# A change to a kernel

A Trainium2 kernel in Tile for eight cores. Each change is traced through the code before it is run; then its result is given, and at the end why.

## The inputs

From the reference program:

~~~python
kernel_name = 'mk_adaln_d1_jaxref_r8_e8062f'
~~~

The reference program's inputs, by name, type and shape, before any split over the cores:

~~~text
L0_attn_src: bfloat16 [4, 1024, 128]
L0_attn_ln1_g: bfloat16 [128]
L0_attn_ln1_b: bfloat16 [128]
L0_attn_ln2_g: bfloat16 [128]
L0_attn_ln2_b: bfloat16 [128]
L0_attn_W1: bfloat16 [128, 512]
L0_attn_b1: bfloat16 [512]
L0_attn_W2: bfloat16 [512, 128]
L0_attn_b2: bfloat16 [128]
L0_ffn_gate_w: bfloat16 [8, 128]
L0_ffn_w1: bfloat16 [8, 512, 128]
L0_ffn_b1: bfloat16 [8, 512]
L0_ffn_w2: bfloat16 [8, 128, 512]
L0_ffn_b2: bfloat16 [8, 128]
L0_ffn_sw1: bfloat16 [512, 128]
L0_ffn_sb1: bfloat16 [512]
L0_ffn_sw2: bfloat16 [128, 512]
L0_ffn_sb2: bfloat16 [128]
L0_c: bfloat16 [4, 128]
L0_wmod: bfloat16 [128, 768]
~~~

## The kernel

This version passes the check below.

~~~python
import numpy as np
import ml_dtypes
from concourse import bass, mybir
from concourse.libnrt import (
    PhysicalAddress,
    get_dma_mask_from_physical,
    logical_to_physical_core_id,
)
BF = mybir.dt.bfloat16
F32 = mybir.dt.float32
I32 = mybir.dt.int32
ACT = mybir.ActivationFunctionType
OP = mybir.AluOpType
AX = mybir.AxisListType
ET = mybir.EngineType
def input_shard_spec():
    return {
        "L0_attn_src": (("core_a", "core_b"), None, None),
        "L0_c": (("core_a", "core_b"), None),
    }
def _consts():
    ident = np.eye(128, dtype=np.float32)
    a = np.arange(128)[:, None]
    b = np.arange(64)[None, :]
    band = ((b <= a) & (a <= b + 64)).astype(np.float32)
    perm = np.zeros((2, 128, 128), np.float32)
    nsum = np.zeros((2, 128, 128), np.float32)
    for t in range(2):
        for gg in range(2):
            for r in range(32):
                perm[t, 32 * (2 * t + gg) + r, 64 * gg + r] = 1.0
            for i in range(4):
                head = 4 * (2 * t + gg) + i
                nsum[t, 8 * head : 8 * head + 8, 64 * gg + 32 + i] = -1.0
    mean = np.eye(128, dtype=np.float32)
    mean[127, :] = -1.0
    mean[:, 127] = 0.0
    wide = np.concatenate([ident, band, -1.0e30 * (1.0 - band), perm[0], perm[1], nsum[0], nsum[1], mean], axis=1)
    r = np.arange(128)
    cols = np.zeros((128, 12), np.float32)
    for gg in range(2):
        for i in range(4):
            q = r - 64 * gg
            cols[:, 4 * gg + i] = ((q >= 8 * i) & (q < 8 * i + 8)) | (q == 32 + i)
    q = r % 64
    cols[:, 8] = q < 32
    cols[:, 9] = (q >= 32) & (q < 36)
    cols[:, 10] = r < 127
    cols[:, 11] = r == 127
    par = np.zeros((2, 128, 10), np.float32)
    for h in range(2):
        t = 64 * np.arange(8)[None, :] + np.arange(128)[:, None]
        ok = (t >= 32) & (t < 544)
        if h == 1:
            ok |= t < 32
        else:
            ok |= t >= 544
        par[h, :, :8] = ok
        par[h, :, 8] = h
        par[h, :, 9] = 1 - h
    wide = np.concatenate([wide.astype(ml_dtypes.bfloat16), cols.view(ml_dtypes.bfloat16)], axis=1)
    return wide, par.reshape(256, 10)
def kernel(tc, ins, outs):
    nc = tc.nc
    V, S, G, T, Y = nc.vector, nc.scalar, nc.gpsimd, nc.tensor, nc.sync
    out = outs[0]
    wide_np, par_np = _consts()
    wide_d = nc.inline_tensor(wide_np, name="k_wide")
    par_d = nc.inline_tensor(par_np, name="k_par")
    x = ins["L0_attn_src"].rearrange("b s d -> (b s) d")
    pid = V.partition_id()
    hb = pid % 2
    with (
        tc.sbuf_pool(name="sb", bufs=1) as sb,
        tc.psum_pool(name="ps", bufs=1) as ps,
    ):
        BUFS = {"big": 2, "hd": 2, "o": 1, "y": 1, "tp0": 1, "tp1": 1}
        def bank(shape, tag, dt=F32):
            return ps.tile(shape, dt, name="ps_" + tag, tag=tag, bufs=BUFS[tag])
        def tp_tile(h, shape):
            return bank(shape, "tp%d" % h, BF)
        xm = sb.tile([128, 4, 128], BF, name="xm")
        xnh = sb.tile([128, 128], BF, name="xnh")
        ones = sb.tile([128, 128], BF, name="ones")
        xa = sb.tile([128, 8, 128], BF, name="xa")
        xh = sb.tile([64, 128], BF, name="xh")
        par2 = sb.tile([128, 2, 10], F32, name="par2")
        par = sb.tile([128, 10], F32, name="par")
        wide = sb.tile([128, 920], BF, name="wide")
        kc = sb.tile([128, 10], F32, name="kc")
        onec = sb.tile([128, 1], BF, name="onec")
        SEL = sb.tile([128, 2, 2, 128], BF, name="SEL")
        ccol = sb.tile([128, 1], BF, name="ccol")
        wmod = sb.tile([128, 768], BF, name="wmod")
        rst = sb.tile([128, 128], BF, name="rst")
        bz = sb.tile([128, 9, 512], BF, name="bz")
        zero = sb.tile([128, 512], BF, name="zero")
        b2a = sb.tile([128, 128], BF, name="b2a")
        b2r = sb.tile([128, 128], BF, name="b2r")
        g2b = sb.tile([128, 2, 128], BF, name="g2b")
        W1 = sb.tile([128, 512], BF, name="W1")
        W2 = sb.tile([128, 4, 128], BF, name="W2")
        w1T = sb.tile([128, 9, 512], BF, name="w1T")
        w2T = sb.tile([128, 4, 9, 128], BF, name="w2T")
        every = sb.tile([128, 7, 2, 2, 128], BF, name="every")
        G.memset(kc[:, 0:1], float(np.exp(-1.0)))
        G.memset(kc[:, 1:2], 1e-5)
        G.memset(kc[:, 2:4], -0.5)
        for k, v in enumerate((1.0, 0.0, 1.0, 0.0, 1.44, 0.09)):
            G.memset(kc[:, 4 + k : 5 + k], v)
        G.memset(onec[:], 1.0)
        G.memset(xnh[:], 0.0)
        for t_ in (b2a, b2r, rst):
            G.memset(t_[:], 0.0)
        V.memset(bz[:], 0.0)
        G.memset(zero[:], 0.0)
        G.memset(ones[:], 1.0)
        G.memset(SEL[:], 0.0)
        S.preload_act_table_set("natural_log_exp_and_others")
        def row(name):
            return ins[name].rearrange("(a d) -> a d", a=1)
        Y.dma_start(out=xa[:], in_=x.rearrange("(i p) d -> p i d", p=128))
        Y.dma_start(out=xh[:], in_=x[480:544, :])
        Y.dma_start(out=par2[:], in_=par_d.rearrange("(h p) n -> p h n", h=2))
        S.dma_start(out=ccol[:], in_=ins["L0_c"].rearrange("a (p o) -> p (a o)", o=1))
        S.dma_start(out=wmod[:], in_=ins["L0_wmod"][:, :])
        S.dma_start(out=wide[:], in_=wide_d[:, :])
        def load_w1(lo, hi):
            src = ins["L0_ffn_sw1"][:, :] if lo == 8 else ins["L0_ffn_w1"][lo:hi].rearrange("e f d -> (e f) d")
            Y.dma_start_transpose(out=w1T[:, lo:hi, :].rearrange("p e f -> p (e f)").unsqueeze(1), in_=src)
        def load_w2(lo, hi):
            src = ins["L0_ffn_sw2"][:, :] if lo == 8 else ins["L0_ffn_w2"][lo:hi].rearrange("e d f -> (e d) f")
            Y.dma_start_transpose(out=w2T[:, :, lo:hi, :].rearrange("p c e d -> p c (e d)"), in_=src)
        load_w1(8, 9)
        load_w1(0, 2)
        Y.dma_start(out=bz[127:128, 8, :], in_=row("L0_ffn_sb1"))
        Y.dma_start(out=bz[127:128, 0:8, :], in_=ins["L0_ffn_b1"].rearrange("(a e) f -> a e f", a=1))
        load_w2(8, 9)
        Y.dma_start(out=g2b[:, 0, :], in_=ins["L0_attn_ln2_g"][:].partition_broadcast(128))
        Y.dma_start(out=g2b[:, 1, :], in_=ins["L0_attn_ln2_b"][:].partition_broadcast(128))
        Y.dma_start(out=b2a[0:8, :], in_=ins["L0_ffn_b2"][:, :])
        Y.dma_start(out=b2a[8:9, :], in_=row("L0_ffn_sb2"))
        Y.dma_start(out=b2r[0:1, :], in_=row("L0_attn_b2"))
        Y.dma_start(out=rst[0:1, :], in_=row("L0_attn_ln1_g"))
        Y.dma_start(out=rst[1:2, :], in_=row("L0_attn_ln1_b"))
        Y.dma_start(out=rst[2:10, :], in_=ins["L0_ffn_gate_w"][:, :])
        Y.dma_start(out=rst[10:14, :], in_=ins["L0_attn_b1"].rearrange("(c p) -> c p", p=128))
        Y.dma_start(out=W1[:], in_=ins["L0_attn_W1"][:, :])
        Y.dma_start(out=W2[:], in_=ins["L0_attn_W2"].rearrange("(c p) d -> p c d", p=128))
        load_w2(0, 2)
        load_w1(2, 8)
        load_w2(2, 8)
        cols = wide[:, 896:920].bitcast(F32)
        mean = wide[:, 768:896]
        ident = wide[:, 0:128]
        band = wide[:, 128:192]
        negb = wide[:, 192:256]
        perm = [wide[:, 256:384], wide[:, 384:512]]
        nsum = [wide[:, 512:640], wide[:, 640:768]]
        def rstd(out_, var):
            S.activation(out=out_, in_=var, func=ACT.Ln, bias=kc[0 : out_.shape[0], 1:2])
            S.activation(out=out_, in_=out_, func=ACT.Exp, scale=-0.5)
        def stats(mv, src, name):
            p = src.shape[0]
            st = sb.tile([128, 6], F32, name=name)
            V.bn_stats(out=st[0:p, :], in_=src)
            V.bn_aggr(out=mv, in_=st[0:p, :])
        th = sb.tile([128, 1], F32, name="th")
        sil = sb.tile([128, 3], BF, name="sil")
        mv1 = sb.tile([128, 5, 2], F32, name="mv1")
        rs1 = sb.tile([128, 5], F32, name="rs1")
        nm1 = sb.tile([128, 5], F32, name="nm1")
        st1 = sb.tile([128, 5, 6], F32, name="st1")
        xn = sb.tile([128, 4, 128], BF, name="xn")
        cs = sb.tile([128, 4], F32, name="cs")
        halo = sb.tile([128, 2, 2], F32, name="halo")
        lim = sb.tile([128, 2], F32, name="lim")
        okb = sb.tile([128, 2], BF, name="okb")
        oki = sb.tile([1, 1], I32, name="oki")
        hT = [sb.tile([128, 320], BF, name="hT%d" % h) for h in range(2)]
        sq = [sb.tile([128, 256], BF, name="sq%d" % h) for h in range(2)]
        rows = sb.tile([128, 2, 128], F32, name="rows")
        arow = sb.tile([128, 2, 128], F32, name="arow")
        G.tensor_tensor(out=th[:], in0=kc[:, 0:1], in1=ccol[:], op=OP.pow)
        def warm(n, w=512, tag="hd"):
            wp = bank([128, 512], tag)
            for _ in range(n):
                T.matmul(wp[:, 0:w], lhsT=zero[:, 0:128], rhs=zero[:, 0:w], start=True, stop=True)
        with tc.manual_schedule(engines={ET.DVE, ET.Activation, ET.PE}):
            V.memset(mv1[:, 4, :], 1.0)
            V.tensor_copy(out=xm[:], in_=xa[:, bass.ds(hb * 4, 4), :])
            V.bn_stats(out=st1[:, 0, :], in_=xm[:, 0, :])
            V.bn_stats(out=st1[:, 1, :], in_=xm[:, 1, :])
            V.tensor_scalar(out=th[:], in0=th[:], scalar1=1.0, scalar2=None, op0=OP.add)
            V.bn_stats(out=st1[0:64, 4, :], in_=xh[:])
            V.reciprocal(out=th[:], in_=th[:])
            V.bn_stats(out=st1[:, 2, :], in_=xm[:, 2, :])
            V.tensor_tensor(out=sil[:, 0:1], in0=ccol[:], in1=th[:], op=OP.mult)
            V.tensor_tensor(out=th[:], in0=ccol[:], in1=th[:], op=OP.mult)
            V.bn_stats(out=st1[:, 3, :], in_=xm[:, 3, :])
            V.tensor_tensor(out=th[:], in0=th[:], in1=sil[:, 0:1], op=OP.subtract)
            V.bn_aggr(out=mv1[:, 0, :], in_=st1[:, 0, :])
            V.bn_aggr(out=mv1[:, 1, :], in_=st1[:, 1, :])
            V.tensor_copy(out=sil[:, 1:2], in_=th[:])
            V.bn_aggr(out=mv1[0:64, 4, :], in_=st1[0:64, 4, :])
            V.bn_aggr(out=mv1[:, 2, :], in_=st1[:, 2, :])
            V.tensor_tensor(out=sil[:, 2:3], in0=th[:], in1=sil[:, 1:2], op=OP.subtract)
            V.bn_aggr(out=mv1[:, 3, :], in_=st1[:, 3, :])
            rstd(rs1[:], mv1[:, :, 1])
            modp = bank([128, 4], "o")
            for k, src in enumerate((1, 0, 4, 3)):
                for q in range(3):
                    T.matmul(modp[:, k : k + 1], lhsT=wmod[:, 128 * src : 128 * src + 128], rhs=sil[:, q : q + 1], start=(q == 0), stop=(q == 2))
            V.tensor_copy(out=par[:], in_=par2[:, bass.ds(hb, 1), :].rearrange("p a n -> p (a n)"))
            V.scalar_tensor_tensor(out=nm1[:], in0=mv1[:, :, 0], scalar=-1.0, in1=rs1[:], op0=OP.mult, op1=OP.mult)
            V.tensor_scalar(out=xn[:, 0, :], in0=xm[:, 0, :], scalar1=mv1[:, 0, 0:1], scalar2=rs1[:, 0:1], op0=OP.subtract, op1=OP.mult)
            V.tensor_scalar(out=xn[:, 1, :], in0=xm[:, 1, :], scalar1=mv1[:, 1, 0:1], scalar2=rs1[:, 1:2], op0=OP.subtract, op1=OP.mult)
            for i in (2, 3):
                S.activation(out=xn[:, i, :], in_=xm[:, i, :], func=ACT.Identity, scale=rs1[:, i : i + 1], bias=nm1[:, i : i + 1])
            V.tensor_tensor(out=cs[:], in0=modp[:], in1=kc[:, 4:8], op=OP.add)
            V.tensor_scalar(out=xnh[0:64, :], in0=xh[:], scalar1=mv1[0:64, 4, 0:1], scalar2=rs1[0:64, 4:5], op0=OP.subtract, op1=OP.mult)
            V.tensor_tensor(out=lim[:], in0=cs[:, 0:2], in1=cs[:, 0:2], op=OP.mult)
            V.tensor_tensor(out=okb[:], in0=lim[:], in1=kc[:, 8:10], op=OP.is_le)
            Mx = sb.tile([128, 128], BF, name="Mx")
            G.tensor_scalar(out=Mx[:], in0=mean, scalar1=cs[:, 2:3], scalar2=None, op0=OP.mult)
            G.tensor_copy(out=Mx[:, 127:128], in_=cs[:, 3:4])
            for s_ in range(2):
                V.tensor_scalar(out=halo[:, s_, :], in0=cs[:, 0:2], scalar1=par[:, 8 + s_ : 9 + s_], scalar2=None, op0=OP.mult)
            okp = bank([128, 1], "y")
            tp = tp_tile(0, [128, 640])
            tph = tp[:, 512:640]
            for i in range(2):
                T.transpose(tp[:, 128 * i : 128 * i + 128], xn[:, i, :], ident)
            T.transpose(tph, xnh[:], ident)
            T.transpose(tp[:, 256:384], xn[:, 2, :], ident)
            T.matmul(okp[:], lhsT=okb[:, 0:1].to_broadcast([128, 128]), rhs=onec[:], start=True, stop=False)
            T.matmul(okp[:], lhsT=okb[:, 1:2].to_broadcast([128, 128]), rhs=onec[:], start=False, stop=True)
            T.transpose(tp[:, 384:512], xn[:, 3, :], ident)
            warm(2)
            tphs = tph[:, bass.ds(32 - hb * 32, 32)]
            V.tensor_copy(out=oki[:], in_=okp[0:1, :])
            V.tensor_scalar(out=hT[0][:, 32:320], in0=tp[:, 0:288], scalar1=cs[:, 0:1], scalar2=cs[:, 1:2], op0=OP.mult, op1=OP.add)
            V.tensor_scalar(out=hT[0][:, 0:32], in0=tphs, scalar1=halo[:, 0, 0:1], scalar2=halo[:, 0, 1:2], op0=OP.mult, op1=OP.add)
            V.tensor_tensor(out=sq[0][:], in0=hT[0][:, 32:288], in1=hT[0][:, 32:288], op=OP.mult)
            S.activation(out=sq[1][:], in_=tp[:, 256:512], func=ACT.Square, scale=cs[:, 0:1], bias=cs[:, 1:2])
            S.activation(out=hT[1][:, 0:288], in_=tp[:, 224:512], func=ACT.Identity, scale=cs[:, 0:1], bias=cs[:, 1:2])
            ops0 = [bank([128, 320], "big") for _ in range(2)]
            for t in range(2):
                T.matmul(ops0[t][:], lhsT=perm[t], rhs=hT[0][:], start=True, stop=False)
            warm(1, 256)
        def fold(e, tag):
            wp = bank([128, 512], tag)
            T.matmul(wp[:], lhsT=Mx[:], rhs=w1T[:, e, :], start=True, stop=True)
            return wp
        def fold2(e, tag):
            wp = bank([128, 512], tag)
            T.matmul(wp[:], lhsT=ident, rhs=bz[:, e, :], start=True, stop=False)
            T.matmul(wp[:], lhsT=Mx[:], rhs=w1T[:, e, :], start=False, stop=True)
            return wp
        def folded2(e, wp):
            S.copy(out=w1T[:, e, :], in_=wp[:])
        def folded(e, wp):
            V.tensor_tensor(out=w1T[:, e, :], in0=wp[:], in1=bz[:, e, :], op=OP.add)
        okr = nc.values_load(oki[0:1, 0:1], engines=[ET.PE, ET.DVE, ET.Pool], min_val=0, max_val=256)
        with tc.If(okr < 256):
            hm = sb.tile([128, 16], F32, name="hm")
            V.tensor_reduce(out=hm[:], in_=ident.rearrange("p (h d) -> p h d", d=8), axis=AX.X, op=OP.add)
            neg = sb.tile([128, 192], F32, name="neg")
            G.memset(neg[:], 0.0)
            G.affine_select(out=neg[:], in_=neg[:], pattern=[[1, 192]], compare_op=OP.is_ge, fill=-3.0e38, base=0, channel_multiplier=-1)
            G.affine_select(out=neg[:], in_=neg[:], pattern=[[-1, 192]], compare_op=OP.is_ge, fill=-3.0e38, base=64, channel_multiplier=1)
            for h in range(2):
                for i in range(2):
                    mx = sb.tile([128, 16], F32, name="mx", tag="mx", bufs=2)
                    for hd in range(16):
                        hq = sb.tile([128, 128], BF, name="hq", tag="hq", bufs=2)
                        V.tensor_scalar(out=hq[:], in0=hT[h][:, 32 + 128 * i : 160 + 128 * i], scalar1=hm[:, hd : hd + 1], scalar2=None, op0=OP.mult)
                        sc = bank([128, 192], "hd")
                        T.matmul(sc[:], lhsT=hq[:], rhs=hT[h][:, 128 * i : 128 * i + 192], start=True, stop=True)
                        sm = sb.tile([128, 192], F32, name="sm", tag="sm", bufs=2)
                        V.tensor_tensor(out=sm[:], in0=sc[:], in1=neg[:], op=OP.add)
                        V.tensor_reduce(out=mx[:, hd : hd + 1], in_=sm[:], axis=AX.X, op=OP.max)
                    mf = sb.tile([128, 16, 8], BF, name="mf", tag="mf", bufs=2)
                    V.memset(mf[:], 0.0)
                    V.tensor_copy(out=mf[:, :, 0], in_=mx[:])
                    mt = tp_tile(1, [128, 128])
                    T.transpose(mt[:], mf[:].rearrange("p h d -> p (h d)"), ident)
                    V.tensor_copy(out=sq[h][:, 128 * i : 128 * i + 128], in_=mt[:])
        mv2 = [sb.tile([128, 2, 2], F32, name="mv2%d" % h) for h in range(2)]
        KA = [sb.tile([128, 2, 320], BF, name="KA%d" % h) for h in range(2)]
        QR = [sb.tile([128, 2, 256], BF, name="QR%d" % h) for h in range(2)]
        QX = [sb.tile([128, 2, 8, 256], BF, name="QX%d" % h) for h in range(2)]
        VW = [sb.tile([128, 4, 16, 9], BF, name="VW%d" % h) for h in range(2)]
        def keys(h, t, src):
            S.activation(out=KA[h][:, t, :], in_=src[:], func=ACT.Identity, scale=cols[:, 8:9], bias=cols[:, 9:10])
        def expand(h, i):
            if h == 0 and i == 7:
                S.activation(out=QX[h][:, :, i, :], in_=QR[h][:], func=ACT.Identity, scale=cols[:, i : i + 1])
            else:
                V.tensor_scalar(out=QX[h][:, :, i, :], in0=QR[h][:], scalar1=cols[:, i : i + 1], scalar2=None, op0=OP.mult)
        def values_t(h):
            tpv = tp_tile(1 - h, [128, 4, 128])
            for j in range(4):
                T.transpose(tpv[:, j, :], hT[h][:, 64 * j : 64 * j + 128], ident)
            return tpv
        def values(h, tpv):
            V.tensor_copy(out=VW[h][:, :, :, 0:8], in_=tpv[:].rearrange("p j (h d) -> p j h d", d=8))
            G.tensor_copy(out=VW[h][:, :, :, 8], in_=par[:, 4 * h : 4 * h + 4].unsqueeze(2).to_broadcast([128, 4, 16]))
        def score(h, u):
            j, t = divmod(u, 2)
            big = bank([128, 8, 64], "hd" if (h, u) in ((0, 3), (0, 5), (0, 7), (1, 2)) else "big")
            pe_mask = True
            T.matmul(big[:], lhsT=KA[h][:, t, 64 * j : 64 * j + 128], rhs=QX[h][:, t, :, 64 * j : 64 * j + 64], start=True, stop=not pe_mask)
            P2 = sb.tile([128, 8, 64], BF, name="P2", tag="P2", bufs=6)
            if pe_mask:
                T.matmul(big[:], lhsT=ident, rhs=negb.unsqueeze(1).to_broadcast([128, 8, 64]), start=False, stop=True)
                S.activation(out=P2[:], in_=big[:], func=ACT.Exp)
            else:
                P = sb.tile([128, 8, 64], BF, name="P", tag="P", bufs=3)
                S.activation(out=P[:], in_=big[:], func=ACT.Exp)
                V.tensor_tensor(out=P2[:], in0=P[:], in1=band.unsqueeze(1).to_broadcast([128, 8, 64]), op=OP.mult)
            return P2
        def weigh(h, u, P2, oT):
            j, t = divmod(u, 2)
            for i in range(4):
                pr = 4 * t + i
                T.matmul(
                    oT[:, j % 2, pr, :],
                    lhsT=P2[:, 2 * i : 2 * i + 2, :].rearrange("p a q -> p (a q)"),
                    rhs=VW[h][:, j, 2 * pr : 2 * pr + 2, :].rearrange("p a d -> p (a d)"),
                    start=True, stop=True,
                )
        def normalise(h, ti, oT):
            n = normal(h, ti, oT)
            next(n)
            return next(n)
        def normal(h, ti, oT):
            rden = sb.tile([128, 2, 8, 2], F32, name="rden%d%d" % (h, ti))
            att = sb.tile([128, 2, 8, 2, 8], BF, name="att%d%d" % (h, ti))
            o5 = oT[:].rearrange("p w a (b d) -> p w a b d", d=9)
            V.reciprocal(out=rden[:], in_=o5[:, :, :, :, 8])
            yield
            for w in range(2):
                V.tensor_tensor(out=att[:, w], in0=o5[:, w, :, :, 0:8], in1=rden[:, w].unsqueeze(3).to_broadcast([128, 8, 2, 8]), op=OP.mult)
            yield att
        def merge(h, ti, att, y1):
            T.matmul(y1[:, ti, :], lhsT=hT[h][:, 32 + 128 * ti : 160 + 128 * ti], rhs=ident, start=True, stop=False)
            for hp in range(2):
                dst = y1[:, ti, :].rearrange("p (a b d) -> p a b d", b=2, d=8)[:, :, hp, :]
                for w in range(2):
                    T.matmul(dst, lhsT=SEL[:, w, hp, :], rhs=att[:, w, :, hp, :], start=False, stop=(w == 1 and hp == 1))
            if h == 0:
                stats(mv2[h][:, ti, :], y1[:, ti, :], "st2%d%d" % (h, ti))
        def rstd2(out_, mv, name):
            if name.endswith("0"):
                return rstd(out_, mv[:, :, 1])
            ve = sb.tile([128, 2], F32, name=name)
            G.tensor_scalar(out=ve[:], in0=mv[:, :, 1], scalar1=1e-5, scalar2=None, op0=OP.add)
            G.tensor_tensor(out=out_, in0=ve[:], in1=kc[:, 2:4], op=OP.pow)
        acc = [sb.tile([128, 2, 128], F32, name="acc%d" % h) for h in range(2)]
        xT = [sb.tile([128, 256], BF, name="xT%d" % h) for h in range(2)]
        h4T = [sb.tile([128, 256], BF, name="h4T%d" % h) for h in range(2)]
        def chain(h, y1):
            rs2 = sb.tile([128, 2], F32, name="rs2%d" % h)
            rstd2(rs2[:], mv2[h], "ve2%d" % h)
            xn2 = sb.tile([128, 2, 128], BF, name="xn2%d" % h)
            yield
            tp2 = tp_tile(1, [128, 2, 128])
            for i in range(2):
                V.tensor_scalar(out=xn2[:, i, :], in0=y1[:, i, :], scalar1=mv2[h][:, i, 0:1], scalar2=rs2[:, i : i + 1], op0=OP.subtract, op1=OP.mult)
            yield
            for i in range(2):
                T.transpose(tp2[:, i, :], xn2[:, i, :], ident)
            x1T = sb.tile([128, 256], BF, name="x1T%d" % h)
            yield
            V.tensor_scalar(out=x1T[:], in0=tp2[:].rearrange("p i n -> p (i n)"), scalar1=RT[:, 0:1], scalar2=RT[:, 1:2], op0=OP.mult, op1=OP.add)
            f1 = sb.tile([128, 4, 256], BF, name="f1%d" % h)
            yield
            fb = [bank([128, 2, 256], ("hd", "tp1")[c2]) for c2 in range(2)]
            for c in (2, 0, 3, 1):
                T.matmul(fb[c // 2][:, c % 2, :], lhsT=W1[:, 128 * c : 128 * c + 128], rhs=x1T[:], start=True, stop=True)
            yield
            for c in (2, 3):
                S.activation(out=f1[:, c, :], in_=fb[1][:, c % 2, :], func=ACT.Relu, bias=BT[:, c : c + 1])
            for c in (0, 1):
                V.tensor_scalar(out=f1[:, c, :], in0=fb[0][:, c, :], scalar1=BT[:, c : c + 1], scalar2=0.0, op0=OP.add, op1=OP.max)
            yield
            y2 = bank([128, 2, 128], "hd")
            mv3 = sb.tile([128, 2, 2], F32, name="mv3%d" % h)
            st3 = sb.tile([128, 2, 6], F32, name="st3%d" % h)
            rs3 = sb.tile([128, 2], F32, name="rs3%d" % h)
            T.matmul(y2[:], lhsT=ones[:], rhs=b2r[:].unsqueeze(1).to_broadcast([128, 2, 128]), start=True, stop=False)
            for i in range(2):
                T.matmul(y2[:, i, :], lhsT=x1T[:, 128 * i : 128 * i + 128], rhs=ident, start=False, stop=False)
                for c in range(4):
                    T.matmul(y2[:, i, :], lhsT=f1[:, c, 128 * i : 128 * i + 128], rhs=W2[:, c, :], start=False, stop=(i == 1 and c == 3))
            yield
            for i in range(2):
                V.bn_stats(out=st3[:, i, :], in_=y2[:, i, :])
            for i in range(2):
                V.bn_aggr(out=mv3[:, i, :], in_=st3[:, i, :])
            rstd2(rs3[:], mv3, "ve3%d" % h)
            yn = sb.tile([128, 2, 128], F32, name="yn%d" % h)
            mv4 = sb.tile([128, 2, 2], F32, name="mv4%d" % h)
            st4 = sb.tile([128, 2, 6], F32, name="st4%d" % h)
            rs4 = sb.tile([128, 2], F32, name="rs4%d" % h)
            yield
            for i in range(2):
                V.scalar_tensor_tensor(out=yn[:, i, :], in0=y2[:, i, :], scalar=mv3[:, i, 0:1], in1=Grow[:], op0=OP.subtract, op1=OP.mult)
            yield
            for i in range(2):
                V.scalar_tensor_tensor(out=acc[h][:, i, :], in0=yn[:, i, :], scalar=rs3[:, i : i + 1], in1=xB[:, 2 * h + i, :], op0=OP.mult, op1=OP.add)
            for i in range(2):
                V.bn_stats(out=st4[:, i, :], in_=acc[h][:, i, :])
            for i in range(2):
                V.bn_aggr(out=mv4[:, i, :], in_=st4[:, i, :])
            rstd2(rs4[:], mv4, "ve4%d" % h)
            xn4 = sb.tile([128, 2, 128], BF, name="xn4%d" % h)
            yield
            tp4 = tp_tile(1, [128, 2, 128])
            for i in range(2):
                V.tensor_scalar(out=xn4[:, i, :], in0=acc[h][:, i, :], scalar1=mv4[:, i, 0:1], scalar2=rs4[:, i : i + 1], op0=OP.subtract, op1=OP.mult)
            yield
            for i in range(2):
                T.transpose(tp4[:, i, :], xn4[:, i, :], ident)
            yield
            V.tensor_scalar(out=xT[h][:], in0=tp4[:].rearrange("p i n -> p (i n)"), scalar1=cols[:, 10:11], scalar2=cols[:, 11:12], op0=OP.mult, op1=OP.add)
            V.tensor_scalar(out=h4T[h][:], in0=tp4[:].rearrange("p i n -> p (i n)"), scalar1=cs[:, 2:3], scalar2=cs[:, 3:4], op0=OP.mult, op1=OP.add)
        WE = [sb.tile([128, 2, 9], F32, name="we%d" % h) for h in range(2)]
        WET = [sb.tile([128, 2, 128], BF, name="weT%d" % h) for h in range(2)]
        WEB = [sb.tile([128, 2, 128], BF, name="web%d" % h) for h in range(2)]
        for h in range(2):
            G.memset(WEB[h][:], 0.0)
        def gate(h):
            we, weT = WE[h], WET[h]
            gp = bank([128, 2, 8], "tp0")
            for i in range(2):
                T.matmul(gp[:, i, :], lhsT=h4T[h][:, 128 * i : 128 * i + 128], rhs=gwT[:], start=True, stop=True)
            lg = sb.tile([128, 2, 8], F32, name="lg%d" % h)
            m8 = sb.tile([128, 2, 8], F32, name="m8%d" % h)
            ex = sb.tile([128, 2, 8], F32, name="ex%d" % h)
            en = sb.tile([128, 2, 8], F32, name="en%d" % h)
            den = sb.tile([128, 2], F32, name="den%d" % h)
            lr = sb.tile([128, 2, 8], F32, name="lr%d" % h)
            web = WEB[h]
            yield
            V.tensor_copy(out=lg[:], in_=gp[:])
            for i in range(2):
                V.max(out=m8[:, i, :], in_=lg[:, i, :])
            yield
            V.tensor_tensor(out=ex[:], in0=lg[:], in1=m8[:, :, 0:1].to_broadcast([128, 2, 8]), op=OP.subtract)
            S.activation(out=ex[:], in_=ex[:], func=ACT.Tanh, scale=0.5)
            V.memset(m8[:, :, 2:8], 3.0e38)
            for i in range(2):
                V.match_replace(out=lr[:, i, :], in_to_replace=m8[:, i, :], in_values=lg[:, i, :], imm_value=-3.0e38)
            yield
            V.memset(we[:, :, 8:9], 1.0)
            V.tensor_tensor(out=lr[:], in0=lr[:], in1=lg[:], op=OP.not_equal)
            yield
            V.tensor_scalar(out=en[:], in0=ex[:], scalar1=-1.0, scalar2=1.0, op0=OP.mult, op1=OP.add)
            yield
            V.reciprocal(out=en[:], in_=en[:])
            yield
            V.scalar_tensor_tensor(out=ex[:], in0=ex[:], scalar=1.0, in1=en[:], op0=OP.add, op1=OP.mult)
            yield
            V.tensor_reduce(out=den[:], in_=ex[:], axis=AX.X, op=OP.add)
            yield
            V.reciprocal(out=den[:], in_=den[:])
            yield
            V.tensor_tensor(out=ex[:], in0=ex[:], in1=den[:].unsqueeze(2).to_broadcast([128, 2, 8]), op=OP.mult)
            yield
            V.tensor_tensor(out=we[:, :, 0:8], in0=ex[:], in1=lr[:], op=OP.mult)
            V.tensor_copy(out=web[:, :, 0:9], in_=we[:])
            yield
            tpw = tp_tile(0, [128, 2, 128])
            for i in range(2):
                T.transpose(tpw[:, i, :], web[:, i, :], ident)
            yield
            V.tensor_copy(out=weT[:], in_=tpw[:])
        fin = [sb.tile([128, 2, 128], BF, name="fin%d" % h) for h in range(2)]
        order = [0, 1, 2, 8, 3, 4, 5, 6, 7]
        hids, counts = {}, {"y": 0, "h": 0}
        def hidden(h, e, part):
            if h == 0:
                if part == 0:
                    hids[h, e] = sb.tile([128, 4, 256], BF, name="hid", tag="hid", bufs=4)
                hid = hids[h, e]
                hd = bank([128, 2, 256], "big")
                for u in range(2):
                    c = 2 * part + u
                    T.matmul(hd[:, u, :], lhsT=w1T[:, e, 128 * c : 128 * c + 128], rhs=xT[0][:], start=True, stop=True)
                S.activation(out=hid[:, 2 * part : 2 * part + 2, :], in_=hd[:], func=ACT.Gelu)
            else:
                hid = hids[h, e, part] = sb.tile([128, 4, 128], BF, name="hidb", tag="hidb", bufs=8)
                hd = bank([128, 4, 128], ("big", "hd")[counts["h"] // 2 % 2])
                counts["h"] += 1
                for c in range(4):
                    T.matmul(hd[:, c, :], lhsT=w1T[:, e, 128 * c : 128 * c + 128], rhs=xT[1][:, 128 * part : 128 * part + 128], start=True, stop=True)
                S.activation(out=hid[:], in_=hd[:], func=ACT.Gelu)
        yps = {}
        odd = sb.tile([128, 2, 128], F32, name="odd")
        YB = dict(zip(order, ("o", "y", "o", "y", "hd", "o", "y", "tp1", "o")))
        def project(h, e, i):
            if h == 0:
                if i == 0:
                    yps[e] = bank([128, 2, 128], YB[e])
                dst, hid = yps[e][:, i, :], hids[h, e][:, :, 128 * i : 128 * i + 128]
            else:
                yb = bank([128, 128], ("y", "tp1", "o", "tp0")[counts["y"] % 4])
                counts["y"] += 1
                dst, hid = yb[:], hids[h, e, i][:]
            for c in range(4):
                T.matmul(dst, lhsT=hid[:, c, :], rhs=w2T[:, c, e, :], start=(c == 0), stop=(c == 3 and e != 8))
            if e == 8:
                T.matmul(dst, lhsT=WET[h][:, i, :], rhs=b2a[:], start=False, stop=True)
            k = order.index(e)
            w, a = WE[h][:, i, e : e + 1], acc[h][:, i, :]
            def add():
                if h == 0 or (k not in (1, 3) or (i == 1 and k == 3)):
                    V.scalar_tensor_tensor(out=(fin if k == 8 else acc)[h][:, i, :], in0=dst, scalar=w, in1=a, op0=OP.mult, op1=OP.add)
                elif k == 1:
                    V.tensor_scalar(out=odd[:, i, :], in0=dst, scalar1=w, scalar2=None, op0=OP.mult)
                else:
                    V.scalar_tensor_tensor(out=odd[:, i, :], in0=dst, scalar=w, in1=odd[:, i, :], op0=OP.mult, op1=OP.add)
                if h == 1 and k == (4, 2)[i]:
                    V.tensor_tensor(out=a, in0=a, in1=odd[:, i, :], op=OP.add)
            return add
        def y1_tile():
            return bank([128, 2, 128], "hd")
        with tc.manual_schedule(engines={ET.DVE, ET.Activation, ET.PE}):
            for t in range(2):
                T.matmul(ops0[t][:, 32:288], lhsT=nsum[t], rhs=sq[0][:], start=False, stop=True)
            for t in range(2):
                S.copy(out=QR[0][:, t, :], in_=ops0[t][:, 32:288])
            tpvA = values_t(0)
            rowp = bank([128, 2, 128], "y")
            for k, src in enumerate((2, 5)):
                for q in range(3):
                    T.matmul(rowp[:, k, :], lhsT=sil[:, q : q + 1].to_broadcast([128, 128]), rhs=wmod[:, 128 * src : 128 * src + 128], start=(q == 0), stop=(q == 2))
            for t in range(2):
                keys(0, t, ops0[t])
            for i in range(8):
                expand(0, i)
            S.copy(out=rows[:], in_=rowp[:])
            S.activation(out=arow[:], in_=rowp[:], func=ACT.Abs)
            g1 = sb.tile([128, 2, 128], F32, name="g1")
            gbr = sb.tile([128, 128], BF, name="gbr")
            G.tensor_scalar(out=arow[:], in0=arow[:], scalar1=0.25, scalar2=None, op0=OP.max)
            G.tensor_scalar(out=g1[:], in0=rows[:], scalar1=0.0, scalar2=2.0, op0=OP.is_ge, op1=OP.mult)
            G.tensor_scalar(out=g1[:], in0=g1[:], scalar1=-1.0, scalar2=None, op0=OP.add)
            G.tensor_tensor(out=g1[:], in0=g1[:], in1=arow[:], op=OP.mult)
            G.tensor_copy(out=gbr[:], in_=g1[:, 1, :])
            for w in range(2):
                for hp in range(2):
                    G.tensor_copy(out=SEL[64 * hp : 64 * hp + 64, w, hp, 64 * w : 64 * w + 64], in_=wide[64 * hp : 64 * hp + 64, 64 * hp : 64 * hp + 64])
            Grow = sb.tile([128, 128], BF, name="Grow")
            Brow = sb.tile([128, 128], F32, name="Brow")
            G.tensor_tensor(out=Grow[:], in0=g1[:, 0, :], in1=g2b[:, 0, :], op=OP.mult)
            G.tensor_tensor(out=Brow[:], in0=g1[:, 0, :], in1=g2b[:, 1, :], op=OP.mult)
            xB = sb.tile([128, 4, 128], F32, name="xB")
            G.tensor_tensor(out=xB[:], in0=xm[:], in1=Brow[:].unsqueeze(1).to_broadcast([128, 4, 128]), op=OP.add)
            G.tensor_tensor(out=b2a[:], in0=b2a[:], in1=g1[:, 1, :], op=OP.mult)
            for e in (8, 0, 1, 2, 3, 4, 5, 6, 7):
                G.tensor_tensor(out=w2T[:, :, e, :], in0=w2T[:, :, e, :], in1=gbr[:].unsqueeze(1).to_broadcast([128, 4, 128]), op=OP.mult)
            values(0, tpvA)
            w8 = fold(8, "hd")
            w0 = fold(0, "hd")
            p, q = {}, {}
            p[0] = score(0, 0)
            V.tensor_scalar(out=hT[1][:, 288:320], in0=tphs, scalar1=halo[:, 1, 0:1], scalar2=halo[:, 1, 1:2], op0=OP.mult, op1=OP.add)
            p[1] = score(0, 1)
            ops1 = []
            for t in range(2):
                ops1.append(bank([128, 320], ("tp0", "y")[t]))
                T.matmul(ops1[t][:], lhsT=perm[t], rhs=hT[1][:], start=True, stop=False)
                T.matmul(ops1[t][:, 32:288], lhsT=nsum[t], rhs=sq[1][:], start=False, stop=True)
                V.tensor_copy(out=QR[1][:, t, :], in_=ops1[t][:, 32:288])
            folded(8, w8)
            folded(0, w0)
            p[2] = score(0, 2)
            oT0 = bank([128, 2, 8, 18], "o")
            weigh(0, 0, p[0], oT0)
            keys(1, 0, ops1[0])
            p[3] = score(0, 3)
            weigh(0, 1, p[1], oT0)
            tpb = tp_tile(1, [128, 128])
            T.transpose(tpb[:], rst[:], ident)
            RT = sb.tile([128, 2], F32, name="RT")
            BT = sb.tile([128, 4], F32, name="BT")
            gwT = sb.tile([128, 8], BF, name="gwT")
            for i in range(4):
                expand(1, i)
            p[4] = score(0, 4)
            weigh(0, 2, p[2], oT0)
            tpvB = values_t(1)
            keys(1, 1, ops1[1])
            p[5] = score(0, 5)
            weigh(0, 3, p[3], oT0)
            for i in range(4, 8):
                expand(1, i)
            V.tensor_copy(out=RT[:], in_=tpb[:, 0:2])
            V.tensor_copy(out=gwT[:], in_=tpb[:, 2:10])
            V.tensor_copy(out=BT[:], in_=tpb[:, 10:14])
            att0 = normalise(0, 0, oT0)
            p[6] = score(0, 6)
            oT1 = bank([128, 2, 8, 18], "y")
            weigh(0, 4, p[4], oT1)
            p[7] = score(0, 7)
            weigh(0, 5, p[5], oT1)
            y1A = y1_tile()
            merge(0, 0, att0, y1A)
            w1 = fold(1, "tp1")
            weigh(0, 6, p[6], oT1)
            weigh(0, 7, p[7], oT1)
            q[0] = score(1, 0)
            q[1] = score(1, 1)
            q[2] = score(1, 2)
            att1 = normalise(0, 1, oT1)
            values(1, tpvB)
            folded(1, w1)
            merge(0, 1, att1, y1A)
            w5 = fold2(5, "tp1")
            rs2 = sb.tile([128, 2], F32, name="rs20")
            rstd(rs2[:], mv2[0][:, :, 1])
            folded2(5, w5)
            w2 = fold(2, "hd")
            q[3] = score(1, 3)
            xn2 = sb.tile([128, 2, 128], BF, name="xn20")
            tp2 = tp_tile(0, [128, 2, 128])
            for i in range(2):
                V.tensor_scalar(out=xn2[:, i, :], in0=y1A[:, i, :], scalar1=mv2[0][:, i, 0:1], scalar2=rs2[:, i : i + 1], op0=OP.subtract, op1=OP.mult)
            for i in range(2):
                T.transpose(tp2[:, i, :], xn2[:, i, :], ident)
            x1T = sb.tile([128, 256], BF, name="x1T0")
            V.tensor_scalar(out=x1T[:], in0=tp2[:].rearrange("p i n -> p (i n)"), scalar1=RT[:, 0:1], scalar2=RT[:, 1:2], op0=OP.mult, op1=OP.add)
            q[4] = score(1, 4)
            oT = bank([128, 2, 8, 18], "o")
            for u in range(4):
                weigh(1, u, q[u], oT)
            f1 = sb.tile([128, 4, 256], BF, name="f10")
            fb = [bank([128, 2, 256], ("y", "tp1")[c2]) for c2 in range(2)]
            for c in (2, 0, 3, 1):
                T.matmul(fb[c // 2][:, c % 2, :], lhsT=W1[:, 128 * c : 128 * c + 128], rhs=x1T[:], start=True, stop=True)
            folded(2, w2)
            w6 = fold2(6, "hd")
            for c in (2, 3):
                S.activation(out=f1[:, c, :], in_=fb[1][:, c % 2, :], func=ACT.Relu, bias=BT[:, c : c + 1])
            for c in (0, 1):
                V.tensor_scalar(out=f1[:, c, :], in0=fb[0][:, c, :], scalar1=BT[:, c : c + 1], scalar2=0.0, op0=OP.add, op1=OP.max)
            att0 = normalise(1, 0, oT)
            folded2(6, w6)
            y2 = bank([128, 2, 128], "tp0")
            T.matmul(y2[:], lhsT=ones[:], rhs=b2r[:].unsqueeze(1).to_broadcast([128, 2, 128]), start=True, stop=False)
            for i in range(2):
                T.matmul(y2[:, i, :], lhsT=x1T[:, 128 * i : 128 * i + 128], rhs=ident, start=False, stop=False)
            mv3 = sb.tile([128, 2, 2], F32, name="mv30")
            rs3 = sb.tile([128, 2], F32, name="rs30")
            for i in range(2):
                for c in (0, 2, 1, 3):
                    T.matmul(y2[:, i, :], lhsT=f1[:, c, 128 * i : 128 * i + 128], rhs=W2[:, c, :], start=False, stop=(i == 1 and c == 3))
            q[5] = score(1, 5)
            w3 = fold2(3, "tp1")
            st3 = sb.tile([128, 2, 6], F32, name="st30")
            for i in range(2):
                V.bn_stats(out=st3[:, i, :], in_=y2[:, i, :])
            for i in range(2):
                V.bn_aggr(out=mv3[:, i, :], in_=st3[:, i, :])
            rstd(rs3[:], mv3[:, :, 1])
            folded2(3, w3)
            q[6] = score(1, 6)
            oT = bank([128, 2, 8, 18], "o")
            weigh(1, 4, q[4], oT)
            q[7] = score(1, 7)
            weigh(1, 5, q[5], oT)
            w7 = fold2(7, "y")
            yn = sb.tile([128, 2, 128], F32, name="yn0")
            mv4 = sb.tile([128, 2, 2], F32, name="mv40")
            st4 = sb.tile([128, 2, 6], F32, name="st40")
            rs4 = sb.tile([128, 2], F32, name="rs40")
            for i in range(2):
                V.scalar_tensor_tensor(out=yn[:, i, :], in0=y2[:, i, :], scalar=mv3[:, i, 0:1], in1=Grow[:], op0=OP.subtract, op1=OP.mult)
            for i in range(2):
                V.scalar_tensor_tensor(out=acc[0][:, i, :], in0=yn[:, i, :], scalar=rs3[:, i : i + 1], in1=xB[:, i, :], op0=OP.mult, op1=OP.add)
            for i in range(2):
                V.bn_stats(out=st4[:, i, :], in_=acc[0][:, i, :])
            for i in range(2):
                V.bn_aggr(out=mv4[:, i, :], in_=st4[:, i, :])
            rstd(rs4[:], mv4[:, :, 1])
            folded2(7, w7)
            dum = sb.tile([128, 2], F32, name="dum")
            S.activation(out=dum[:], in_=rs4[:], func=ACT.Gelu)
            weigh(1, 6, q[6], oT)
            weigh(1, 7, q[7], oT)
            y1B = y1_tile()
            merge(1, 0, att0, y1B)
            w4 = fold2(4, "tp1")
            folded2(4, w4)
            warm(2)
            nb = normal(1, 1, oT)
            next(nb)
            xn4 = sb.tile([128, 2, 128], BF, name="xn40")
            tp4 = tp_tile(0, [128, 2, 128])
            for i in range(2):
                V.tensor_scalar(out=xn4[:, i, :], in0=acc[0][:, i, :], scalar1=mv4[:, i, 0:1], scalar2=rs4[:, i : i + 1], op0=OP.subtract, op1=OP.mult)
                T.transpose(tp4[:, i, :], xn4[:, i, :], ident)
            att1 = next(nb)
            st2 = sb.tile([128, 2, 6], F32, name="st21")
            V.bn_stats(out=st2[:, 0, :], in_=y1B[:, 0, :])
            merge(1, 1, att1, y1B)
            V.tensor_scalar(out=xT[0][:], in0=tp4[:].rearrange("p i n -> p (i n)"), scalar1=cols[:, 10:11], scalar2=cols[:, 11:12], op0=OP.mult, op1=OP.add)
            V.tensor_scalar(out=h4T[0][:], in0=tp4[:].rearrange("p i n -> p (i n)"), scalar1=cs[:, 2:3], scalar2=cs[:, 3:4], op0=OP.mult, op1=OP.add)
            acts = []
            def accumulate(n):
                for _ in range(n):
                    acts.pop(0)()
            ga_, cb_ = gate(0), chain(1, y1B)
            units = [(e, i) for i in range(2) for e in order]
            def step(g):
                next(g, None)
            def h(k, part):
                hidden(0, order[k], part)
            def p(k, part):
                acts.append(project(0, order[k], part))
            def hb(*ks):
                for k in ks:
                    hidden(1, *units[k])
            h(0, 0)
            h(0, 1)
            V.bn_stats(out=st2[:, 1, :], in_=y1B[:, 1, :])
            for i in range(2):
                V.bn_aggr(out=mv2[1][:, i, :], in_=st2[:, i, :])
            step(cb_)
            step(ga_)
            step(ga_)
            h(1, 0)
            step(ga_)
            step(ga_)
            h(1, 1)
            step(cb_)
            step(ga_)
            step(ga_)
            p(0, 0)
            step(ga_)
            h(2, 0)
            step(cb_)
            p(0, 1)
            step(ga_)
            h(2, 1)
            step(cb_)
            step(ga_)
            p(1, 0)
            step(ga_)
            h(3, 0)
            step(cb_)
            step(ga_)
            step(cb_)
            step(ga_)
            p(1, 1)
            h(3, 1)
            step(ga_)
            step(cb_)
            accumulate(2)
            step(ga_)
            h(4, 0)
            step(cb_)
            accumulate(2)
            p(2, 0)
            h(4, 1)
            p(2, 1)
            step(cb_)
            h(5, 0)
            p(3, 0)
            accumulate(2)
            h(5, 1)
            p(3, 1)
            step(cb_)
            h(6, 0)
            accumulate(2)
            p(4, 0)
            h(6, 1)
            p(4, 1)
            h(7, 0)
            step(cb_)
            p(5, 0)
            accumulate(2)
            h(7, 1)
            p(5, 1)
            h(8, 0)
            step(cb_)
            step(cb_)
            h(8, 1)
            p(6, 0)
            gb_ = gate(1)
            hb(0)
            step(gb_)
            accumulate(2)
            p(6, 1)
            step(gb_)
            hb(1)
            step(gb_)
            p(7, 0)
            accumulate(1)
            step(gb_)
            p(7, 1)
            accumulate(1)
            step(gb_)
            step(gb_)
            hb(2)
            step(gb_)
            accumulate(1)
            step(gb_)
            hb(3)
            p(8, 0)
            step(gb_)
            accumulate(1)
            p(8, 1)
            step(gb_)
            hb(4)
            step(gb_)
            hb(5)
            acts.append(project(1, *units[0]))
            hb(6)
            acts.append(project(1, *units[1]))
            step(gb_)
            accumulate(2)
            step(gb_)
            done = 2
            for k in range(7, len(units) + 1):
                if k < len(units):
                    hb(k)
                for _ in range(2 if k - done > 2 else 1):
                    while len(acts) > 1:
                        acts.pop(0)()
                    acts.append(project(1, *units[done]))
                    done += 1
            while done < len(units):
                acts.append(project(1, *units[done]))
                acts.pop(0)()
                done += 1
            for f in acts:
                f()
        def dest(lo, hi, h, i):
            return out.rearrange("b (r h i p) d -> p (b r) h i d", r=2, h=2, p=128)[:, lo:hi, h, i, :]
        for h in range(2):
            for i in range(2):
                S.dma_start(out=dest(0, 1, h, i), in_=fin[h][:, i : i + 1, :])
        G.tensor_copy(out=every[0:1, 0, 0, 0, 0:2], in_=h4T[1][0:1, 0:2])
        with tc.collective(replica_groups=[list(range(8))], shared_outs=[every[:]], sems=3) as cc:
            for arm in tc.SwitchCoreId([ET.Pool, ET.SP], n=256):
                rank = arm.logical % 8
                par_ = arm.node_id_4 & 1
                base = arm.logical - rank
                phys = [logical_to_physical_core_id(base + r, par_, trn_type="TRN2") for r in range(8)]
                masks = [get_dma_mask_from_physical(phys[r], phys[0]) for r in range(8)]
                root = PhysicalAddress.from_phys(phys[0], node_id=arm.node_id_4)
                if rank == 0:
                    cc.wait_entry_barrier(synchronizes=[every[:]])
                inc = sum(bin(m).count("1") for m in masks[1:])
                for k, (h, tiles) in enumerate(((0, (0, 1)), (1, (0,)), (1, (1,)))):
                    ii = slice(tiles[0], tiles[-1] + 1)
                    if rank:
                        cc.remote_dma(
                            every[:, rank - 1, h, ii, :], fin[h][:, ii, :], remote_sem=cc.sems[k],
                            pid=root.pnc, routing_id=root.rid, dma_engine_mask=masks[rank],
                        )
                    else:
                        cc.wait_inc(cc.sems[k], inc, acquire=[every[:]])
                        for i in tiles:
                            Y.dma_start(out=dest(1, 8, h, i), in_=every[:, :, h, i, :])
~~~

## The check

Each version is built for the chip and then run in the instruction-level simulator with its race detector on. The run must end, and the outputs must be finite and agree with the reference within bounds. A version can fail by a data race, a semaphore race, a deadlock, NaN or inf, wrong values, a read of memory that it has not written, or a refusal by the build. The simulator fills memory that was never written with NaN and refuses most reads of bytes that still belong to an earlier tile. Tile gives a tile its slot at its first write; tiles of one tag take their slots in the order in which the code first writes them, while other ready work may be reordered; a deadlock over slots is found when the kernel is built.

## Change 1, to the kernel above

~~~diff
--- before.py
+++ after.py
@@ -262,7 +262,7 @@
         def folded(e, wp):
             V.tensor_tensor(out=w1T[:, e, :], in0=wp[:], in1=bz[:, e, :], op=OP.add)
         okr = nc.values_load(oki[0:1, 0:1], engines=[ET.PE, ET.DVE, ET.Pool], min_val=0, max_val=256)
-        with tc.If(okr < 256):
+        with tc.If(okr < 257):
             hm = sb.tile([128, 16], F32, name="hm")
             V.tensor_reduce(out=hm[:], in_=ident.rearrange("p (h d) -> p h d", d=8), axis=AX.X, op=OP.add)
             neg = sb.tile([128, 192], F32, name="neg")
~~~

### Trace

1. The diff has one hunk: `tc.If(okr < 256)` becomes `tc.If(okr < 257)`. No tile, tag, shape, semaphore or index is edited. What changes is when the block under the `If` executes. That block touches `hm`, `neg`, `mx`, `hq`, `sm`, `mf`, PSUM tags "hd" and "tp1", reads of `hT[0]`, `hT[1]` and `ident`, and writes of `sq[0]`, `sq[1]`.

2. What value does `okr` take? `okb` is `V.tensor_tensor(... op=OP.is_le)`, 0 or 1 in [128, 2]. The two `okp` matmuls sum each column over 128 partitions against `onec` = 1.0, and the second accumulates on the first (`start=False`). The maximum is 128 + 128 = 256, and `values_load` declares `max_val=256`. Under the old test, 256 skips the block and anything lower enters it. Under the new test every value from 0 to 256 enters. The block is now unconditional at run time on all eight cores.

3. Is the block's arithmetic compatible with the rest? It stores a row maximum in row 8*hd of `sq[h]` and zeros in the other seven rows, through `mf[:, :, 0]` and a transpose. `nsum` puts -1.0 over rows `8 * head : 8 * head + 8`, so the later matmul subtracts the maximum where it previously subtracted the squared norm. A shift common to all keys of a query cancels between numerator and denominator. Replacing the shift is therefore harmless if the maximum is finite and right.

4. Does `neg` select the right window? For i=0, query p is at column 32 + p and the keys are columns 0 to 191. The first select keeps k - p >= 0 and the second keeps 64 + p - k >= 0, so keys p to p + 64 survive. This matches `band`, and the fill of -3.0e38 is finite in fp32.

5. Could slots or banks block? `ops0` holds both "big" slots across the `If`, and the block uses no "big". `sc` uses "hd", two slots, whose earlier occupants are the `warm` tiles, with no later reader. `mt` uses "tp1", whose first occupant it is. `tp` remains in "tp0", needed later through `tphs`, and the block does not ask for "tp0". 1 + 1 + 1 + 1 + 2 + 2 = 8 banks, as before. No wait cycle appears.

6. Are the engines in the block covered? The listed engines are PE, DVE and Pool. The block issues V, T and G instructions only, and G touches only `neg` in SBUF, so the GpSimd ban on PSUM is respected.

7. Who writes the `hT` columns that the block reads? Reads: `rhs=hT[h][:, 128 * i : 128 * i + 192]`, and `hq` from `32 + 128 * i : 160 + 128 * i`.
 - h=0, i=0: columns 0 to 191. h=0, i=1: 128 to 319. The writers `hT[0][:, 32:320]` and `hT[0][:, 0:32]` stand before the `If`. All are written.
 - h=1, i=0: columns 0 to 191. The writer `S.activation(out=hT[1][:, 0:288], ...)` covers them.
 - h=1, i=1: columns 128 to 319. That writer stops at 287. Columns 288 to 319 remain.

8. Is there another writer of `hT[1][:, 288:320]` ahead of the block? The only one is `V.tensor_scalar(out=hT[1][:, 288:320], in0=tphs, ...)`, which stands after `p[0] = score(0, 0)` in the second manual schedule, well after the `If`. No memset covers `hT`. The `If` is a discrete unit and instructions outside cannot interleave into it, and the later write follows the earlier read in traced order. The suspicion holds: at h=1, i=1, hd=0 the matmul streams 32 columns that nothing has written.

9. What follows from that read? `hT[1]` is the only tile of its name in its pool, so the bytes are fresh and hold NaN fill. Were it not refused, `sc[:, 160:192]` would be NaN, and `sm` would keep NaN after adding `neg`. The hq operand, columns 160 to 287 for i=1, is written, so only the moving operand is bad.

10. Forecast: the block now runs on every core, and on every schedule its last trip reads `hT[1]` columns 288 to 319 before their sole writer. The unwritten read is met first, and NaN is its consequence, ranked second. Slots, mask and shift arithmetic give no earlier fault.

Verdict before the run: it reads memory that it has not written, or goes out of bounds (chance of passing: 4 in 100).

### Result

The version read memory that it had not written, or went out of bounds.

~~~text
concourse.bass_interp.WorkerFailure: Worker process crashed during simulation: 1 (exit code 1), 2 (exit code 1), 3 (exit code 1), 4 (exit code 1), 5 (exit code 1), 6 (exit code 1), 7 (exit code 1), 8 (exit code 1)
Worker 1 raised RuntimeError: Attempt to read data for sbuf tensor hT1_183 (id: 43) accessed memory that's partially uninitialized
(The other workers' errors are in this exception's `raised`, and on stderr.)
~~~

## Trying a fix

Step 8 found this: the message's "sbuf tensor hT1_183", "partially uninitialized", is `hT[1]`, whose columns 288 to 319 have no writer before the `If`. The repair must supply their halo values first; a memset would give wrong keys to the maximum, so the existing write moves ahead.

~~~diff
--- before.py
+++ after.py
@@ -242,4 +242,5 @@
             V.tensor_scalar(out=hT[0][:, 32:320], in0=tp[:, 0:288], scalar1=cs[:, 0:1], scalar2=cs[:, 1:2], op0=OP.mult, op1=OP.add)
             V.tensor_scalar(out=hT[0][:, 0:32], in0=tphs, scalar1=halo[:, 0, 0:1], scalar2=halo[:, 0, 1:2], op0=OP.mult, op1=OP.add)
+            V.tensor_scalar(out=hT[1][:, 288:320], in0=tphs, scalar1=halo[:, 1, 0:1], scalar2=halo[:, 1, 1:2], op0=OP.mult, op1=OP.add)
             V.tensor_tensor(out=sq[0][:], in0=hT[0][:, 32:288], in1=hT[0][:, 32:288], op=OP.mult)
             S.activation(out=sq[1][:], in_=tp[:, 256:512], func=ACT.Square, scale=cs[:, 0:1], bias=cs[:, 1:2])
@@ -568,5 +569,4 @@
             p, q = {}, {}
             p[0] = score(0, 0)
-            V.tensor_scalar(out=hT[1][:, 288:320], in0=tphs, scalar1=halo[:, 1, 0:1], scalar2=halo[:, 1, 1:2], op0=OP.mult, op1=OP.add)
             p[1] = score(0, 1)
             ops1 = []
~~~

`tphs` and `halo[:, 1, :]` are ready at the new place, and with columns 0 to 287 from the activation all 320 columns are written before the `If`. No tile or bank is added, and `tp` is only read earlier. The remaining risk is the block itself, whose later steps the first fault hid: its mask, its transposed maxima and their bf16 rounding. The maximum is a shift common to a query's keys, so values should agree. Chance of passing: 88 in 100.

The patched version passed the check.

The run confirms that the fault is gone and, with `okr < 257` still in place, that the block's maxima serve as shifts within the bounds; the patched version was not run on a chip. The moved write cures the fault and keeps the whole change.

## Why change 1 failed

A block made unconditional needs every byte that it reads to be written before the read, ahead of the block or earlier inside it. Before the change the test `okr < 256` skipped the block whenever all 256 checks held, so the late halo write did no harm on that path.

A chip would take whatever bytes lay there into the scores of the last 128 queries. `neg` keeps keys p to p + 64, and the unwritten keys are 160 to 191, so for ordinary finite scores only the last 32 queries (p from 96) can take their row maxima from them, and so `sq[1]` can hold values from bytes not yet computed; inf there could reach the other rows too. How far the output would move was not run.

The trace in hindsight. The forecast was right. Steps 7 and 8 decided it and hold. Step 9's spread of NaN into `sc` and `sm` was not run, since the read was refused. Steps 3 to 5 forecast no other fault from the shift, the mask or the slots, and the patched version, in which the block runs on all cores, passed. The passing kernel before the change contains the same matmul; its test kept the matmul from executing when `okr` was 256.

To carry over. When a change to a condition makes a rarely taken block run, check for each slice that the block reads, at its last trip, that every column has a writer before the read, ahead of the block or earlier inside it, and not only after it.
